# A change to a kernel

A Trainium2 kernel in raw Bass. Each change is traced through the code before it is run; then its result is given, and at the end why.

## The inputs

From the reference program:

~~~python
kernel_name = 'mk_flamingo_gated_d2_seqx_r8_b8f67b'
~~~

The reference program's inputs, by name, type and shape:

~~~text
x: float32 [4, 256, 256]
ctx_2048: float32 [4, 1601, 256]
g_xattn: float32 [2]
g_ffn: float32 [2]
L0_xattn_ln_w: float32 [256]
L0_xattn_ln_b: float32 [256]
L0_xattn_wq: float32 [2048, 256]
L0_xattn_wq_scale: float32 []
L0_xattn_q_in_scale: float32 [256]
L0_xattn_wqx: float32 [2048, 256]
L0_xattn_wqx_scale: float32 []
L0_xattn_qx_in_scale: float32 [256]
L0_xattn_wk: float32 [1024, 256]
L0_xattn_wk_scale: float32 []
L0_xattn_k_in_scale: float32 [256]
L0_xattn_wv: float32 [1024, 256]
L0_xattn_wv_scale: float32 []
L0_xattn_v_in_scale: float32 [256]
L0_xattn_w_kv_x: float32 [2048, 256]
L0_xattn_qln_w: float32 [128]
L0_xattn_qln_b: float32 [128]
L0_xattn_kln_w: float32 [128]
L0_xattn_kln_b: float32 [128]
L0_xattn_qxln_w: float32 [128]
L0_xattn_qxln_b: float32 [128]
L0_xattn_kxln_w: float32 [128]
L0_xattn_kxln_b: float32 [128]
L0_xattn_wproj: float32 [256, 4096]
L0_xattn_proj_w_scale: float32 []
L0_xattn_proj_in_scale: float32 []
L0_xattn_proj_smooth: float32 [4096]
L0_ffn_Wg: float32 [8, 256]
L0_ffn_W1: float32 [8, 128, 256]
L0_ffn_W2: float32 [8, 256, 128]
L0_ffn_W3: float32 [8, 128, 256]
L0_ffn_bias: float32 [8]
L1_xattn_Wq: float32 [256, 256]
L1_xattn_Wk: float32 [256, 256]
L1_xattn_Wv: float32 [256, 256]
L1_ffn_pweight: float32 [256, 256, 4]
L1_ffn_nweight: float32 [256, 256, 4]
L1_ffn_exps: float32 [4]
L1_ffn_bexps: float32 [4]
L1_ffn_mask_weight: float32 [4]
L1_ffn_scale: float32 [1]
L1_ffn_pbias: float32 [256, 4]
L1_ffn_nbias: float32 [256, 4]
L1_ffn_biasscale: float32 [1]
~~~

## The kernel

This version passes the check below. Parts that the changes do not touch are left out, as marked.

~~~python
import itertools
from contextlib import ExitStack
import concourse.bass as bass
from concourse import mybir
F32 = mybir.dt.float32
BF16 = mybir.dt.bfloat16
I16 = mybir.dt.int16
ALU = mybir.AluOpType
ACT = mybir.ActivationFunctionType
AX = mybir.AxisListType
P = 128
B, S, H = 4, 256, 256
SC = 1601
IC = H // P
NT = B * S // P
TB = S // P
D = 128
G = 8
HPG = 2
NQ = TB * HPG
KT = (SC + P - 1) // P
TAIL = SC - (KT - 1) * P
NGB = G * B
SELFC = KT * P
PCOLS = SELFC + S
KC = SC + S
KCOLS = KC + 2
KTILES = KT + TB
HALVES = ((0, 1024), (1024, PCOLS))
WCOLS = 2 * HPG * D + 4 * D
CQ, CQX, CK, CKX, CV, CVX = 0, 256, 512, 640, 768, 896
STAGE = 2 * IC * SC + 4 * IC * S
# ... lines 33 to 40 left out
ROUND_F8 = 1.5 * 2.0 ** 20
LEAST_BITS, ROUND_BITS = 0x3C80, 0x0A40
# ... lines 43 to 51 left out
REST = (B - 1) * S
COLS = ["ln_w", "ln_b", "s_q", "s_qx", "s_k", "s_v"]
DCOLS = ["qln_w", "qln_b", "qxln_w", "qxln_b", "kxln_w", "kxln_b", "kln_w", "kln_b"]
SCAL = ["wq", "wqx", "wk", "wv", "pw", "pin", "gx0", "gx1", "gf0", "gf1", "scale", "bscale"]
# ... lines 56 to 58 left out
SEMS = """
x_in x_rest const_in w_in0 w_in1 ctx_in0 ctx_in1 ctx_in2 w_out wq_out ctx_out xq_out0 xq_out1
ident_zero ident_done mhalf_done w_sum w_cent gate_tanh consts_ready
ln_stats ln_aggr ln_eps ln_rs ln_out xw_turned xw_done
w_hi w_hi_pool w_lo_dve w_lo_pool ctx_hi ctx_lo_dve ctx_lo_pool
xq_scaled xq_step xq_done
ld_k ld_q ld_v ld_xq rs_row rs_in0 rs_in1
pa_full k_sq k_bias k_lo sums_out ssq_out kr_pow rst_out v_hi v_lo st_done mv_done rs_pow nm_done normed
q_hi q_t32 q_lo pw_in pw_last pw_hi pw_lo acc_done
bank_full mm negmax exp_s sum_read p_pad p_hi p_lo s_hi s_lo
pt0_in0 pt0_in1 pt1_in0 pt1_in1 tv_done pv_free clipped y_exp y_mag y_add yq_done
# ... lines 70 to 81 left out
def w_view(t, c0):
    if c0 < CK:
        at, width, c = 2 * 2 * IC * D, 2 * HPG * D, c0
    elif c0 < CV:
        at, width, c = 0, 2 * D, c0 - CK
    else:
        at, width, c = 2 * 2 * IC * D + 2 * IC * 2 * HPG * D, 2 * D, c0 - CV
    return t[:, at:at + 2 * IC * width].rearrange("p (a i c) -> p a i c", a=2, i=IC)[:, :, :, c:]
def build(nc, A, out):
    m = Mem()
    whole = ExitStack()
    with whole:
        s = {n: whole.enter_context(nc.semaphore(n)) for n in SEMS}
        m.A, m.out = A, out
        m.w_split = nc.dram_tensor("w_split", (G, P, 2 * IC * WCOLS), BF16, kind="Internal").ap()
        m.context_d = nc.dram_tensor("context_d", (B, P, 2 * IC * SC), BF16, kind="Internal").ap()
        m.inputs_d = nc.dram_tensor("inputs_d", (B, P, 4 * IC * S), BF16, kind="Internal").ap()
        m.rs_d = nc.dram_tensor("rs_d", (2, SQN, SQW), F32, kind="Internal").ap()
        allocate(nc, m, whole)
        block = whole.enter_context(nc.Block())
# ... lines 102 to 106 left out
def allocate(nc, m, whole):
    def sb(ctx, name, shape, dt):
        return ctx.enter_context(nc.sbuf_tensor(name, shape, dt))
    def ps(name, shape, dt):
        return whole.enter_context(nc.psum_tensor(name, shape, dt))
    m.x = sb(whole, "x", [P, NT, H], F32)
    m.ident = sb(whole, "ident", [P, P], F32)
    m.mhalf = sb(whole, "mhalf", [P, 64], F32)
    m.cols = sb(whole, "cols", [P, len(COLS) * IC], F32)
    m.dcols = sb(whole, "dcols", [P, len(DCOLS)], F32)
    m.scal = sb(whole, "scal", [P, len(SCAL)], F32)
    m.gate = sb(whole, "gate", [P, 4], F32)
    m.rank = sb(whole, "rank", [P, NT, NE], F32)
    m.ones = sb(whole, "ones", [P, R], F32)
    m.rsmc = sb(whole, "rsmc", [P, 2 * G * HPG], F32)
    m.st = sb(whole, "st", [P, NT, 6], F32)
    m.mv = sb(whole, "mv", [P, NT, 2], F32)
# ... lines 124 to 129 stand in the diff
    m.pv = ps("pv", [P, 512], F32)
    m.pa = ps("pa", [P, 512], F32)
    with ExitStack() as attn:
# ... lines 133 to 135 left out
        m.rin = sb(attn, "rin", [P, 4 * IC], F32)
        m.win = sb(attn, "win", [P, 4 * IC], F32)
        with ExitStack() as c:
# ... lines 139 to 155 stand in the diff
            m.stage = [sb(c, f"stage{i}", [P, STAGE], BF16) for i in range(2)]
            m.wsb = sb(c, "wsb", [P, 2 * IC * WCOLS], BF16)
# ... lines 158 to 168 left out
            m.S32 = [sb(c, f"S32_{i}", [P, PCOLS], F32) for i in range(2)]
# ... lines 170 to 172 left out
            m.PB = [sb(c, f"PB{i}", [P, 2 * PCOLS], BF16) for i in range(2)]
# ... lines 174 to 195 left out
        with ExitStack() as c:
# ... lines 197 to 204 left out
            m.route = {n: sb(c, "r_" + n, [P, NT, NE], F32) for n in (
                "ex", "sig", "s1", "eq", "key", "oh", "oh2", "ew")}
# ... lines 207 to 215 left out
            stg = [sb(c, "l1_ctx0", [P, IC, 2, SC], BF16), None]
            qb = [sb(c, "QB0", [P, HQ, S], BF16), None]
# ... lines 218 to 237 left out
            m.OS = [sb(c, f"l1_O{i}", [P, S], F32) for i in range(2)]
            m.den = sb(c, "l1_den", [P, TB, 4], F32)
            m.att = sb(c, "l1_att", [P, TB, 4, D1], F32)
        with ExitStack() as c:
            stg[1] = sb(c, "l1_ctx1", [P, IC, 2, SC], BF16)
            qb[1] = sb(c, "QB1", [P, HQ, S], BF16)
            kt[1] = sb(c, "KT1_1", [P, HQ, KT * P], BF16)
            v1[1] = sb(c, "V1_1", [P, KT, NH1, VC], F32)
            m.P1 = [sb(c, f"P1_{i}", [P, 4 * S], F32) for i in range(4)]
        m.stg, m.QB, m.KT1, m.V1 = stg, qb, kt, v1
def col(m, n, ic):
    at = COLS.index(n) * IC + ic
    return m.cols[:, at:at + 1]
def dcol(m, n):
    return m.dcols[:, DCOLS.index(n):DCOLS.index(n) + 1]
def sc(m, n):
# ... lines 254 to 260 stand in the diff
    return m.rawh[:, :, c0 % 512:c0 % 512 + width]
def split_weights(m, g, c0, width):
    if g == 0:
        return w_view(m.wsb, c0)[:, :, :, 0:width]
    if g == 1:
        return w_view(m.wo, c0)[:, :, :, 0:width]
    if c0 < CK:
        return m.woh.rearrange("p (a i c) -> p a i c", a=2, i=IC)[:, :, :, c0:c0 + width]
    at = (c0 - CK) // 256 * 1024
    return m.woh[:, at:at + 1024].rearrange("p (a i c) -> p a i c", a=2, i=IC)[:, :, :, c0 % 256:c0 % 256 + width]
# ... lines 271 to 291 left out
PIECES = ((0, 0, SC), (1, 0, 801), (1, 801, SC))
def ctx_half(m, b, ic):
    o = 2 * ic * SC
    return m.stage[b % 2][:, o:o + 2 * SC].rearrange("p (a s) -> p a s", a=2)
def ctx_piece(m, b, i):
    ic, a, z = PIECES[i]
    if i == 0:
        raw = m.stage[b % 2][:, 2 * SC:4 * SC].bitcast(F32)
# ... lines 300 to 303 left out
    else:
        raw = m.stage[b % 2][:, 4 * SC:4 * SC + 2 * (z - a)].bitcast(F32)
    return raw, ctx_half(m, b, ic)[:, :, a:z]
# ... lines 307 to 318 stand in the diff
    if keys and g > 2:
        wait_split(e, s, g - 1, False)
# ... lines 321 to 339 left out
def sp_load_piece(e, m, s, b, i, part):
    ic, a, z = PIECES[i]
    if part == 0:
        if i == 0 or b == 3:
            e.wait_ge(s["pa_full"], made(first_of(2) - 4 + b, "V3"))
# ... lines 345 to 351 left out
        s[f"ctx_in{i}"], 16)
# ... lines 353 to 360 stand in the diff
        e.wait_ge(s["ctx_lo_dve"], 2 * IC)
        e.wait_ge(s["ctx_lo_pool"], 2 * IC if b < 2 else pieces_before(b + 1, 0))
# ... lines 363 to 373 stand in the diff
    e.dma_start(m.x[:, 0:TB, :], x[:, 0:TB, :]).then_inc(s["x_in"], 16)
# ... lines 375 to 386 left out
def pool_layernorm(e, m, s, k, eps, a=0, b=NT):
    e.wait_ge(s["ln_aggr"], k + 1)
    e.tensor_scalar(m.rs[:, a:b], m.mv[:, a:b, 1], eps, None, ALU.add).then_inc(s["ln_eps"], 1)
    e.wait_ge(s["ln_eps"], k + 1)
    e.tensor_tensor(m.rs[:, a:b], m.rs[:, a:b], m.mhalf[:, 0:b - a], ALU.pow).then_inc(s["ln_rs"], 1)
def pool_both_norms(e, m, s, k, a, b):
    e.wait_ge(s["ln_aggr"], k + 1)
# ... lines 394 to 403 stand in the diff
    wait_weights(e, s, g, c0)
# ... lines 405 to 408 left out
    for ic in range(IC):
# ... lines 410 to 412 left out
        e.tensor_tensor(out[:, 1, ic, :], raw[:, ic, :], out[:, 0, ic, :], ALU.subtract).then_inc(s["w_lo_pool"], 1)
def pool_context_low(e, m, s, b, ic):
    out = ctx_half(m, b, ic)
    e.wait_ge(s["ctx_hi"], IC * b + ic + 1)
    e.tensor_tensor(out[:, 1, 1024:], m.cf[ic][:, 1024:], out[:, 0, 1024:], ALU.subtract).then_inc(s["ctx_lo_pool"], 1)
def pool_piece_low(e, m, s, b, i):
    raw, out = ctx_piece(m, b, i)
    e.wait_ge(s["ctx_hi"], pieces_before(b, i) + 1)
    e.tensor_tensor(out[:, 1, :], raw, out[:, 0, :], ALU.subtract).then_inc(s["ctx_lo_pool"], 1)
# ... lines 422 to 448 left out
def dve_normalise(e, m, s, k, x, out, a=0, b=NT):
    e.wait_ge(s["ln_aggr"], k + 1)
    e.wait_ge(s["ln_rs"], k + 1)
    for t in range(a, b):
        i = e.tensor_scalar(out[:, t, :], x[:, t, :], m.mv[:, t, 0:1], m.rs[:, t:t + 1], ALU.subtract, ALU.mult)
# ... lines 454 to 457 left out
def dve_sum_weights(e, m, s, g):
    keys = raw_weights(m, g, CK, 2 * D)
    wait_weights(e, s, g, CK)
    for ic in range(IC):
        i = e.tensor_reduce(m.wsum[g % 2][:, ic, :], keys[:, ic, :].rearrange("p (k d) -> p k d", k=2), AX.X, ALU.add)
    i.then_inc(s["w_sum"], 1)
def dve_centre_weights(e, m, s, g):
    e.wait_ge(s["w_sum"], g + 1)
    for ic in range(IC):
        keys = raw_weights(m, g, CK, 2 * D)[:, ic, :].rearrange("p (k d) -> p k d", k=2)
        i = e.scalar_tensor_tensor(keys, m.wsum[g % 2][:, ic, :].unsqueeze(2).broadcast_to([P, 2, D]), -1.0 / D, keys,
                                   ALU.mult, ALU.add)
    i.then_inc(s["w_cent"], 1)
def dve_weights_low(e, m, s, g, k):
    c0, width, n = parts_of(g)[k]
    out, raw = split_weights(m, g, c0, width), raw_weights(m, g, c0, width)
    for ic in range(IC):
        e.wait_ge(s["w_hi"], parts_before(g) + IC * k + ic + 1)
        if n is None:
            e.tensor_tensor(out[:, 1, ic, :], raw[:, ic, :], out[:, 0, ic, :], ALU.subtract).then_inc(s["w_lo_dve"], 1)
            continue
        e.scalar_tensor_tensor(out[:, 1, ic, :], raw[:, ic, :], m.win[:, n * IC + ic:n * IC + ic + 1], out[:, 0, ic, :],
                               ALU.mult, ALU.subtract).then_inc(s["w_lo_dve"], 1)
def dve_context_low(e, m, s, b, ic):
    out = ctx_half(m, b, ic)
    e.wait_ge(s["ctx_hi"], IC * b + ic + 1)
# ... lines 484 to 517 stand in the diff
    e.wait_ge(s["x_in"], 16)
    dve_statistics(e, m, s, 0, m.x, 0, TB)
    e.wait_ge(s["const_in"], 64)
    for n, (kind, ws, _, _) in enumerate(KINDS):
        at = COLS.index("s_" + kind) * IC
        e.tensor_scalar(m.win[:, n * IC:(n + 1) * IC], m.cols[:, at:at + IC], sc(m, ws), None, ALU.mult)
    e.reciprocal(m.rin[:, :], m.cols[:, 2 * IC:6 * IC]).then_inc(s["consts_ready"], 1)
# ... lines 525 to 528 left out
    for ic in range(IC):
# ... lines 530 to 543 left out
def act_weights_high(e, m, s, g, k):
    c0, width, n = parts_of(g)[k]
    out, raw = split_weights(m, g, c0, width), raw_weights(m, g, c0, width)
# ... lines 547 to 551 left out
    for ic in range(IC):
# ... lines 553 to 555 left out
        e.activation(out[:, 0, ic, :], raw[:, ic, :], ACT.Copy, scale=m.win[:, n * IC + ic:n * IC + ic + 1]).then_inc(
            s["w_hi"], 1)
def act_mean_weights(e, m, s, g):
# ... lines 559 to 561 left out
    for ic, k in itertools.product(range(IC), range(2)):
        at = slice(k * D, (k + 1) * D)
        i = e.activation(out[:, 1, ic, at], keys[:, ic, at], ACT.Copy, scale=-1.0 / D,
# ... lines 565 to 569 left out
    for ic, k in itertools.product(range(IC), range(2)):
        at = slice(k * D, (k + 1) * D)
# ... lines 572 to 576 left out
def act_piece_high(e, m, s, b, i):
    raw, out = ctx_piece(m, b, i)
    e.wait_ge(s[f"ctx_in{i}"], 32 * (b - 1) + (0 if i == 2 else 32))
    if i:
# ... lines 581 to 595 stand in the diff
    e.activation(m.gate[:, :], m.scal[:, at:at + 4], ACT.Tanh).then_inc(s["gate_tanh"], 1)
    e.wait_ge(s["consts_ready"], 1)
    act_weights_high(e, m, s, 0, 0)
    act_weights_high(e, m, s, 0, 1)
    act_scaled_inputs(e, m, s, 0)
    act_context_high(e, m, s, 0, 0)
    act_scaled_inputs(e, m, s, 1)
    act_context_high(e, m, s, 0, 1)
    act_weights_high(e, m, s, 0, 2)
    act_scaled_inputs(e, m, s, 2)
    act_weights_high(e, m, s, 0, 3)
    act_scaled_inputs(e, m, s, 3)
def pe_turn_normed(e, m, s, rest):
    if rest == 0:
        e.wait_ge(s["ident_done"], 1)
    e.wait_ge(s["ln_out"], rest + 1)
    for ic in range(IC):
        for t in range(*((TB, NT) if rest else (0, TB))):
            at = TB * P * IC + ic * REST + (t - TB) * P if rest else ic * S + t * P
            i = e.transpose(m.score[:, at:at + P], m.xn[:, t, ic * P:(ic + 1) * P], m.ident[:, :])
# ... lines 616 to 634 left out
BIAS = (SELF0 + S, SC)
XEND = SELFC - HALVES[1][0]
def batch_of(it):
    return it % 2 if it < PAIRS else it // G
def group_of(it):
    return it // 2 if it < PAIRS else it % G
def first_of(b):
    return b if b < 2 else G * b
# ... lines 643 to 647 left out
    at = ORDER.index(what)
# ... lines 649 to 654 left out
def ctx_op(m, it, part, ic, a, b):
    o = (2 * ic + part) * SC
    return m.stage[batch_of(it) % 2][:, o + a:o + b]
def xq_op(m, it, kind, ic, a, b):
    o = 2 * IC * SC + (kind * IC + ic) * S
    return m.stage[batch_of(it) % 2][:, o + a:o + b]
# ... lines 661 to 667 left out
    at = SLOT[what] - 3
    if it >= NGB:
        it, at = it - 1, SLOT["PR"]
    elif at < 0:
        it, at = it - 1, at + len(SLOTS)
# ... lines 673 to 676 left out
    before = SLOTS[at][-1]
# ... lines 678 to 693 left out
def sp_attention(e, m, s):
# ... lines 695 to 733 left out
    def turn_p(n, h):
# ... lines 735 to 744 left out
            e.wait_ge(s["tv_done"], 2 * (k - 2) + h + 1)
        e.dma_start_transpose(m.PT[k % 2][:, 2 * a // P:2 * b // P, (n % 2) * P:(n % 2 + 1) * P],
# ... lines 747 to 755 stand in the diff
            sp_reload(e, m, s)
        turn_p(4 * it - 1, 0)
# ... lines 758 to 763 left out
        for b, i in PIECES_AT.get(it, ()):
            sp_load_piece(e, m, s, b, i, 0)
            sp_load_piece(e, m, s, b, i, 1)
        if it in INPUTS_AT:
# ... lines 768 to 781 left out
        if it < NGB:
            load_projection(it - 1)
# ... lines 784 to 792 stand in the diff
        turn_p(4 * it + 2, 0)
        turn_p(4 * it + 2, 1)
# ... lines 795 to 797 left out
def pool_attention(e, m, s):
    def query_norm(it, i):
# ... lines 800 to 804 left out
        e.tensor_scalar(m.ars[i][:, :], m.amv[i][:, :, 1], EPS5, 1.0, ALU.add, ALU.mult).then_inc(s["rs_pow"], 1)
# ... lines 806 to 809 left out
    def query_low(it, i):
# ... lines 811 to 818 left out
        e.tensor_tensor(m.QT[it % 2][:, kind, 1, :], m.t32[:, :], m.QT[it % 2][:, kind, 0, :],
                        ALU.subtract).then_inc(s["q_lo"], 1)
# ... lines 821 to 829 left out
    def projection_low(i):
# ... lines 831 to 833 left out
        e.tensor_tensor(m.wpb[:, 1, :], raw_projection(m, i), m.wpb[:, 0, :], ALU.subtract).then_inc(s["pw_lo"], 1)
    def split_self(n):
        if not 0 <= n < 4 * NGB:
            return
        hi = m.PB[n % 2][:, 2 * HALVES[1][0] + XEND:HALVES[1][0] + PCOLS]
        lo = m.PB[n % 2][:, HALVES[1][0] + PCOLS + XEND:2 * PCOLS]
        p = m.S32[n % 2][:, SELFC:PCOLS]
# ... lines 841 to 847 left out
        e.tensor_tensor(lo, p, hi, ALU.subtract).then_inc(s["s_lo"], 1)
    def add_magnitudes(k):
# ... lines 850 to 854 left out
        e.tensor_tensor(m.yt[:, :], m.yq[k % 2][:, :], m.ym[k % 2][:, :], ALU.add).then_inc(s["y_add"], 1)
    def take_magnitudes(k):
        if not 0 <= k < 2 * NGB:
            return
        it, pr = k // 2, k % 2
# ... lines 860 to 862 left out
            e.wait_ge(s["pa_full"], made(it - 2 + LAG, "PR"))
# ... lines 864 to 869 stand in the diff
                e.memset(m.S32[i][:, SC:SELFC], 0.0).then_inc(s["p_pad"], 1)
# ... lines 871 to 880 left out
        if it == -1:
            pool_split_weights(e, m, s, 1, 0)
            pool_round_end(e, m, s, 4)
# ... lines 884 to 886 left out
        for b, i in SPLIT_AT.get(it, ())[0:1]:
            pool_piece_low(e, m, s, b, i)
        key_norm(it + 1)
        if it == -1:
            pool_round_end(e, m, s, 5)
        split_self(4 * it + 1)
        add_magnitudes(2 * it - 2)
# ... lines 894 to 899 stand in the diff
            pool_layernorm(e, m, s, 2, EPS5, 0, EARLY)
# ... lines 901 to 903 left out
def dve_attention(e, m, s):
    def keys_low(it, i):
# ... lines 906 to 911 left out
        if i == 3:
            if it < 2:
                bias, hi, lo = m.dcols[:, 5:8:2], kk[:, 0, SC::KC - SC + 1], kk[:, 1, SC::KC - SC + 1]
                e.tensor_scalar(hi, bias, float(D) ** -0.5, None, ALU.mult).then_inc(s["k_bias"], 1)
                e.wait_ge(s["k_bias"], it + 1)
                e.scalar_tensor_tensor(lo, bias, float(D) ** -0.5, hi, ALU.mult, ALU.subtract)
            e.scalar_tensor_tensor(kk[:, 1, a:SC], bank[:, 0:SC - a], dcol(m, "kxln_w"), kk[:, 0, a:SC], ALU.mult,
                                   ALU.subtract)
            e.scalar_tensor_tensor(kk[:, 1, SC + 1:b + 1], bank[:, SC - a:b - a], dcol(m, "kln_w"), kk[:, 0, SC + 1:b + 1],
                                   ALU.mult, ALU.subtract).then_inc(s["k_lo"], 1)
            return
        e.scalar_tensor_tensor(kk[:, 1, a:b], bank[:, 0:b - a], dcol(m, "kxln_w"), kk[:, 0, a:b], ALU.mult,
                               ALU.subtract).then_inc(s["k_lo"], 1)
    def values_low(it, i):
# ... lines 926 to 930 left out
        if i < 3:
            e.tensor_tensor(flat(vv[:, 1, 4 * i:4 * i + 4, :]), bank[:, :], flat(vv[:, 0, 4 * i:4 * i + 4, :]),
                            ALU.subtract).then_inc(s["v_lo"], 1)
            return
        e.tensor_tensor(flat(vv[:, 1, 12:14, :]), bank[:, 0:256], flat(vv[:, 0, 12:14, :]), ALU.subtract)
        e.tensor_tensor(vv[0:TAIL, 1, 14, :], bank[0:TAIL, 256:384], vv[0:TAIL, 0, 14, :],
                        ALU.subtract).then_inc(s["v_lo"], 1)
# ... lines 938 to 952 left out
    def squares_out(it):
# ... lines 954 to 959 left out
        e.tensor_scalar(m.ssc[0:SQW, :].rearrange("p (g t) -> p g t", g=SQG), sums, D * EPS5, None,
                        ALU.add).then_inc(s["ssq_out"], 1)
    def projected(i):
        if not 0 <= i < NGB:
            return
        b, g = batch_of(i), group_of(i)
# ... lines 966 to 969 left out
        else:
            e.wait_ge(s["acc_done"], i)
            e.tensor_tensor(acc, bank[:, :], acc, ALU.add).then_inc(s["acc_done"], 1)
# ... lines 973 to 975 left out
        it, par = n // 4, n % 2
        a, b, at, key = ((0, 1024, 0, 0), (1024, SC, 1024, 1024), (SELF0, SELF0 + S, SELFC, SC))[piece]
# ... lines 978 to 991 left out
    def offset(n):
# ... lines 993 to 998 left out
        for kind in range(2):
            c, top = m.score[:, BIAS[kind]:BIAS[kind] + 1], m.mx[par][:, kind:kind + 1]
            i = e.scalar_tensor_tensor(m.nmx[par][:, kind:kind + 1], top, c, c, ALU.add, ALU.subtract, reverse1=True)
        i.then_inc(s["negmax"], 1)
    def p_lo(n, h):
# ... lines 1004 to 1009 left out
        e.scalar_tensor_tensor(m.PB[n % 2][:, lo:lo + b - a], m.S32[n % 2][:, a:b], m.rsum[n % 2][:, 1:2],
                               m.PB[n % 2][:, 2 * a:a + b], ALU.mult, ALU.subtract).then_inc(s["p_lo"], 1)
# ... lines 1012 to 1029 left out
    def exponents(k):
# ... lines 1031 to 1036 left out
        e.tensor_scalar(m.ye[:, :].bitcast(I16), y[:, :].bitcast(I16), 0x7F80, None,
                        ALU.bitwise_and).then_inc(s["y_exp"], 1)
        e.wait_ge(s["y_exp"], k + 1)
        e.tensor_scalar(m.ym[k % 2][:, :].bitcast(I16), m.ye[:, :].bitcast(I16), LEAST_BITS, ROUND_BITS, ALU.max,
                        ALU.add).then_inc(s["y_mag"], 1)
    for it in range(-1, NGB + LAG - 1):
# ... lines 1043 to 1062 left out
        if it == NGB:
# ... lines 1064 to 1066 left out
            for stage in range(len(ROUTER_STAGES)):
                dve_router(e, m, s, 0, stage)
# ... lines 1069 to 1073 left out
        keys_low(it + 1, 2)
        if it == -1:
# ... lines 1076 to 1081 stand in the diff
            dve_round_add(e, m, s, 4)
        p_lo(4 * it, 0)
# ... lines 1084 to 1096 left out
        if it == -1:
            dve_round_start(e, m, s, 5)
# ... lines 1099 to 1112 left out
        if it == -1:
            dve_round_start(e, m, s, 6)
# ... lines 1115 to 1121 left out
        if it == NGB:
            e.wait_ge(s["l1w_hi"], 1)
            e.tensor_tensor(m.w1[:, 1, :, :], l1_raw(m), m.w1[:, 0, :, :], ALU.subtract).then_inc(s["l1w_lo"], 1)
        invert(4 * it + 2)
        scaled(4 * it + 3, 1)
        scaled(4 * it + 3, 2)
        values_low(it + 1, 3)
# ... lines 1129 to 1134 stand in the diff
        elif 0 <= it < SPLITS:
            dve_weights_low(e, m, s, it // 2 + 2, 4)
# ... lines 1137 to 1148 left out
def act_attention(e, m, s):
    def keys_high(it, i):
# ... lines 1151 to 1157 left out
        c = min(b, SC)
        e.activation(kk[:, 0, a:c], bank[:, 0:c - a], ACT.Copy, scale=dcol(m, "kxln_w"))
        if c < b:
            e.activation(kk[:, 0, c + 1:b + 1], bank[:, c - a:b - a], ACT.Copy, scale=dcol(m, "kln_w"))
# ... lines 1162 to 1176 left out
    def query_norm(it, i):
# ... lines 1178 to 1183 left out
        for k in range(NQ):
            a = e.activation(m.kn[i][:, k * D:(k + 1) * D], bank[:, k * D:(k + 1) * D], ACT.Identity,
                             bias=m.anm[i][:, k:k + 1], scale=m.ars[i][:, k:k + 1])
        a.then_inc(s["normed"], 1)
    def query_full(it, i):
# ... lines 1189 to 1195 left out
        e.activation(m.t32[:, :], bank_of(m, f"TQ{i}")[:, :], ACT.Identity, scale=dcol(m, w + "_w"),
# ... lines 1197 to 1221 left out
    def exponentials(n):
# ... lines 1223 to 1228 left out
        x, own = m.S32[par][:, 0:SC], m.S32[par][:, SELFC:PCOLS]
        e.activation(x, x, ACT.Exp, bias=m.nmx[par][:, 1:2], accum_out=m.sums[par][:, 1:2])
        e.activation(own, own, ACT.Exp, bias=m.nmx[par][:, 0:1], accum_out=m.sums[par][:, 0:1]).then_inc(s["exp_s"], 1)
    def p_hi(n, h):
# ... lines 1233 to 1238 left out
        e.activation(m.PB[n % 2][:, 2 * a:a + b], m.S32[n % 2][:, a:b], ACT.Copy, scale=m.rsum[n % 2][:, 1:2]).then_inc(
            s["p_hi"], 1)
    for it in range(-1, NGB + LAG - 1):
        if it == 0:
            e.wait_ge(s["p_pad"], 4)
            e.wait_ge(s["w_lo_dve"], 16)
# ... lines 1245 to 1252 stand in the diff
            act_context_high(e, m, s, 1, 0)
        if it <= NGB:
# ... lines 1255 to 1260 left out
        if it == -1:
            act_scaled_inputs(e, m, s, 4)
        exponentials(4 * it)
# ... lines 1264 to 1269 stand in the diff
            act_scaled_inputs(e, m, s, 5)
        p_hi(4 * it, 0)
# ... lines 1272 to 1276 left out
        for b, i in SPLIT_AT.get(it, ())[0:1]:
# ... lines 1278 to 1285 left out
        if it == -1:
            act_scaled_inputs(e, m, s, 6)
# ... lines 1288 to 1304 left out
        query_full(it + 1, 1)
        for b, i in SPLIT_AT.get(it, ())[1:]:
# ... lines 1307 to 1312 stand in the diff
        norms_out(it + 1)
        exponentials(4 * it + 2)
# ... lines 1315 to 1322 left out
        if it == -1:
            act_scaled_inputs(e, m, s, 7)
# ... lines 1325 to 1329 left out
def pe_attention(e, m, s):
# ... lines 1331 to 1333 left out
    def keys(it, i):
# ... lines 1335 to 1338 left out
        if i == 0:
# ... lines 1340 to 1346 left out
            elif it == first_of(batch_of(it)):
                e.wait_ge(s["ctx_lo_pool"], pieces_before(batch_of(it) + 1, 0))
        a, b = i * 512, min((i + 1) * 512, SC)
        for n, (ic, part, w) in enumerate(inner):
            r = e.matmul(bank[:, 0:b - a], wk[:, w, ic, D:2 * D], ctx_op(m, it, part, ic, a, b), start=(n == 0),
                         stop=(n == 5))
# ... lines 1353 to 1359 stand in the diff
        r.then_inc(s["pa_full"], 1)
    def squares(it):
# ... lines 1362 to 1382 left out
    def values(it, i):
# ... lines 1384 to 1398 left out
                                 start=(n == 0), stop=(n == 5))
# ... lines 1400 to 1406 stand in the diff
                             start=(n == 0), stop=(n == 3))
            for n, (ic, part, w) in enumerate(inner):
                r = e.matmul(bank[0:TAIL, 2 * D:3 * D], ctx_op(m, it, part, ic, SC - TAIL, SC), wv[:, w, ic, D:2 * D],
                             start=(n == 0), stop=(n == 5))
        r.then_inc(s["pa_full"], 1)
    def queries(it, i):
# ... lines 1413 to 1415 left out
        wait_bank(e, s, it, f"Q{i}")
# ... lines 1417 to 1429 stand in the diff
                r = e.matmul(bank[:, tt * 256:(tt + 1) * 256], xq_op(m, it, kind, ic, tt * P, (tt + 1) * P),
# ... lines 1431 to 1462 left out
    def scores(n, half):
        if not 0 <= n < 4 * NGB:
            return
        it, q = n // 4, n % 4
# ... lines 1467 to 1475 left out
        parts = ((1, 0, 512, 0), (1, 512, 1024, 512)) if half == 0 else (
            (1, 1024, 1536, 1024), (1, 1536, SC + 1, 1536), (0, SC + 1, KCOLS, SELF0))
        for kind, a, b, at in parts:
            for k, (qp, kp) in enumerate(THREE):
                i = e.matmul(m.score[:, at:at + b - a], qt[:, kind, qp, q * P:(q + 1) * P], kk[:, kp, a:b],
# ... lines 1481 to 1485 left out
        it = k // 2
# ... lines 1487 to 1505 left out
    for it in range(-1, NGB + LAG - 1):
# ... lines 1507 to 1577 left out
    at = slice(part * WIDE // 2, (part + 1) * WIDE // 2)
# ... lines 1579 to 1598 left out
def dve_raw_low(e, m, s, k):
    _, hi, lo = raw_parts(m)[k]
    e.wait_ge(s["wp_hi"], k + 1)
    e.tensor_tensor(lo, m.raw[k % 2][:, :], hi, ALU.subtract).then_inc(s["wp_lo"], 1)
def dve_add_projected(e, m, s, part):
# ... lines 1604 to 1607 left out
    e.scalar_tensor_tensor(flat(m.x[:, a:b, :]), flat(m.acc[:, a:b, :]), m.gate[:, 0:1], flat(m.x[:, a:b, :]), ALU.mult,
                           ALU.add).then_inc(s["proj_added"], 1)
# ... lines 1610 to 1621 left out
    for j, ic in enumerate(halves):
# ... lines 1623 to 1630 left out
def dve_turned_low(e, m, s, k):
    e.wait_ge(s["ln2_x32"], k + 1)
    e.tensor_tensor(turned_tokens(m.f_xT[:, 1, :, :], k), turned_tokens(m.f_x32, k), turned_tokens(m.f_xT[:, 0, :, :], k),
                    ALU.subtract).then_inc(s["ln2_lo"], 1)
# ... lines 1635 to 1640 left out
        for ic in range(IC):
# ... lines 1642 to 1644 left out
def act_gate(e, m, s, part):
    a, b = ROUTES[part]
    e.wait_ge(s["gate_full"], part + 1)
    e.activation(flat(m.route["ex"][:, a:b, :]), m.tb[part][:, 0:(b - a) * NE], ACT.Exp,
                 scale=-1.0).then_inc(s["gate_exp"], 1)
# ... lines 1650 to 1671 left out
        then(e.tensor_scalar(t["ex"], t["ex"], 1.0, None, ALU.add))
# ... lines 1673 to 1699 left out
        for k, (ic, a, b) in enumerate((ic, a, b) for ic in range(IC) for a, b in THREE):
# ... lines 1701 to 1722 left out
def act_up(e, m, s, n):
# ... lines 1724 to 1727 left out
    e.activation(m.f_th[i][:, :], m.score[:, 2 * i * 512:(2 * i + 1) * 512], ACT.Tanh, scale=0.5).then_inc(s["f_tanh"], 1)
# ... lines 1729 to 1735 left out
def dve_up(e, m, s, n):
# ... lines 1737 to 1740 left out
    e.scalar_tensor_tensor(th[:, :], th[:, :], 1.0, h1, ALU.add, ALU.mult).then_inc(s["f_mid"], 1)
# ... lines 1742 to 1750 left out
def dve_turn(e, m, s, n):
    i = n % 2
    e.wait_ge(s["g_hi"], n + 1)
    e.tensor_tensor(m.f_gT[i][:, 1, :], m.tb[0][:, :], m.f_gT[i][:, 0, :], ALU.subtract).then_inc(s["g_lo"], 1)
def dve_down(e, m, s, n):
# ... lines 1756 to 1759 left out
    e.scalar_tensor_tensor(m.x[:, t, :], m.pv[:, 0:H], m.gate[:, 2:3], m.x[:, t, :], ALU.mult,
                           ALU.add).then_inc(s["f_added"], 1)
# ... lines 1762 to 1788 left out
def act_feed_forward(e, m, s):
    for n in range(1, FFN_STEPS):
# ... lines 1791 to 1798 left out
        if n in (8, 9):
            i = n - 8
            e.wait_ge(s["praw_in"], 16 * (i + 1))
            e.activation(m.praw[i][:, :], m.praw[i][:, :], ACT.Tanh, scale=0.5).then_inc(s["fw_tanh"], 1)
        if n == 10:
            e.wait_ge(s["const_in"], 64 + 48)
            e.activation(m.b_coef[:, :], m.b_bits[:, 2, :], ACT.Exp, scale=-1.0).then_inc(s["fw_coef"], 1)
# ... lines 1806 to 1842 left out
    for what, at, first in (("norm_start", 40, 0), ("norm_end", 45, 1)):
# ... lines 1844 to 1915 left out
def pool_prepare(e, m, s, b, what, c):
    if what == "norm_start":
        e.wait_ge(s["xmv_done"], b + 1)
        e.tensor_scalar(m.l1_rs[:, :], m.l1_mv[:, :, 1], EPS5, None, ALU.add).then_inc(s["xrs_eps"], 1)
        e.wait_ge(s["xrs_eps"], b + 1)
        e.tensor_tensor(m.l1_rs[:, :], m.l1_rs[:, :], m.mhalf[:, 0:TB], ALU.pow).then_inc(s["xrs_done"], 1)
    elif what == "product":
# ... lines 1923 to 1925 left out
        e.tensor_scalar(rr, ss, 1.0 / D1, EPS6, ALU.mult, ALU.add).then_inc(s["l1_rr0"], 1)
# ... lines 1927 to 1939 left out
def dve_prepare(e, m, s, b, what, c):
# ... lines 1941 to 1961 left out
    elif what == "turn_x":
        e.wait_ge(s["xT_hi"], TB * b + c + 1)
        e.tensor_tensor(m.l1_xT[:, 1, :, :].rearrange("p i t -> p (i t)"), x_bank(m, b)[:, 0:IC * P],
                        m.l1_xT[:, 0, :, :].rearrange("p i t -> p (i t)"), ALU.subtract).then_inc(s["xT_lo"], 1)
    elif what == "product":
# ... lines 1967 to 1973 left out
        e.tensor_reduce(m.l1_ss[k % 3][0:rows, :], m.l1_sq[0:rows, :].rearrange("p (h d) -> p h d", d=D1),
                        AX.X, ALU.add).then_inc(s["l1_ss"], 1)
    elif what == "stack":
# ... lines 1977 to 1990 left out
        e.tensor_tensor(part[1], twice, part[0], ALU.subtract).then_inc(s["stack_up"], 1)
def dve_ffn_weights(e, m, s, k):
    bits, coef, raw, pb, bias = m.b_bits, m.b_coef, m.praw[0], m.b_pb, m.l1_ffn_b
    top = float(2 ** NBITS - 1)
    if k == 0:
        e.wait_ge(s["fw_coef"], 1)
        e.tensor_scalar(coef[:, :], coef[:, :], 1.0, None, ALU.add).then_inc(s["fw_step"], 1)
# ... lines 1998 to 2002 left out
        e.tensor_scalar(coef[:, :], coef[:, :], sc(m, "scale"), 0.5, ALU.mult, ALU.mult).then_inc(s["fw_step"], 1)
    elif k == 1:
        e.wait_ge(s["fw_tanh"], 2)
        e.tensor_tensor(raw[:, :], raw[:, :], m.praw[1][:, :], ALU.subtract).then_inc(s["fw_step"], 1)
# ... lines 2007 to 2011 left out
    elif k == 3:
        e.wait_ge(s["fw_step"], 6)
        e.tensor_reduce(flat(m.b_w32[:, :, :]), raw[:, :].rearrange("p (w n) -> p w n", n=NBITS), AX.X,
                        ALU.add).then_inc(s["fw_step"], 1)
# ... lines 2016 to 2020 left out
    elif k == 5:
        e.wait_ge(s["const_in"], 64 + 48)
        e.tensor_tensor(pb[:, :, :], pb[:, :, :], m.b_nb[:, :, :], ALU.subtract).then_inc(s["fw_step"], 1)
# ... lines 2024 to 2027 left out
    elif k == 7:
        e.wait_ge(s["fw_step"], 10)
        e.tensor_reduce(bias[:, :], pb[:, :, :], AX.X, ALU.add).then_inc(s["fw_step"], 1)
    elif k == 8:
# ... lines 2032 to 2034 left out
        e.tensor_scalar(bias[:, :], bias[:, :], top, ROUND_INT, ALU.mult, ALU.add).then_inc(s["fw_step"], 1)
        e.wait_ge(s["fw_step"], 13)
        e.tensor_scalar(bias[:, :], bias[:, :], ROUND_INT, 1.0 / top, ALU.subtract, ALU.mult).then_inc(s["fw_step"], 1)
# ... lines 2038 to 2045 left out
def dve_last(e, m, s, b, what):
# ... lines 2047 to 2058 left out
    elif what == "split":
# ... lines 2060 to 2063 left out
        e.tensor_tensor(lo, bank[:, :], hi, ALU.subtract).then_inc(s["last_lo"], 1)
    else:
# ... lines 2066 to 2068 left out
        e.scalar_tensor_tensor(m.x[:, n, :], product_bank(m, b, t), m.gate[:, 3:4], m.x[:, n, :], ALU.mult,
                               ALU.add).then_inc(s["last_mul"], 1)
        e.wait_ge(s["last_mul"], n + 1)
        e.tensor_tensor(m.x[:, n, :], m.x[:, n, :], m.l1_ffn_b[:, :], ALU.add).then_inc(s["last_add"], 1)
# ... lines 2073 to 2077 left out
        for ic in range(IC):
# ... lines 2079 to 2086 left out
    for k, (ic, a, w) in enumerate((ic, a, w) for ic in range(IC) for a, w in THREE):
# ... lines 2088 to 2090 left out
def dve_layer1(e, m, s):
    def copied(b, hq):
# ... lines 2093 to 2096 left out
        e.tensor_copy(m.OS[h % 2][:, :], m.pv[:, 0:S]).then_inc(s["l1_os"], 1)
    def third(b, hq):
# ... lines 2099 to 2107 left out
        e.scalar_tensor_tensor(xs, m.att[:, :, :, :].rearrange("p t h d -> p t (h d)"), m.gate[:, 1:2], xs, ALU.mult,
                               ALU.add).then_inc(s["l1_added"], 1)
    for n in range(B * L1T + 2):
# ... lines 2111 to 2119 left out
        for done in range(B - 1):
            norm, scale, turn, _, product = last_turns(done)
# ... lines 2122 to 2149 left out
def act_layer1(e, m, s):
    def exponentials(b, u, half):
# ... lines 2152 to 2161 left out
        if u % L1U < L1U - 1:
            e.activation(pr[:, :], bank, ACT.Exp, scale=float(D1) ** -0.5).then_inc(s["l1_exp"], 1)
        else:
            e.activation(pr[0:TAIL, :].rearrange("p (h t) -> p h t", h=2)[:, :, 0:S],
                         bank[0:TAIL, :].rearrange("p (h t) -> p h t", h=2)[:, :, 0:S], ACT.Exp,
                         scale=float(D1) ** -0.5).then_inc(s["l1_exp"], 1)
# ... lines 2168 to 2187 left out
        for ic in range(IC):
            i = e.transpose(bank[:, ic * P:(ic + 1) * P], m.l1_xn[:, c, ic * P:(ic + 1) * P], m.ident[:, :])
        i.then_inc(s["xt_full"], 1)
    elif what in PARTS:
# ... lines 2192 to 2225 left out
def pe_layer1(e, m, s):
# ... lines 2227 to 2251 left out
    def times_v(b, u, tt):
# ... lines 2253 to 2264 left out
        for j in range(4):
            at = (2 * (j % 2) + tt) * S
            r = e.matmul(m.pv[j * R:j * R + VC, 0:S], m.V1[p][0:rows, t, 4 * hq + j, :],
                         probabilities(m, n, j // 2)[0:rows, at:at + S], start=(t == 0), stop=(t == KT - 1),
# ... lines 2269 to 2331 left out
    pe_layer1(e, m, s)
def kernel(**inputs):
# ... lines 2334 to 2340 stand in the diff
        A[name] = nc.dram_tensor("in_" + name, a.shape, mybir.dt.from_np(a.dtype), kind="ExternalInput").ap()
    out = nc.dram_tensor("out_0", (B * S, H), F32, kind="ExternalOutput").ap()
    build(nc, A, out)
    r = run_bass_kernel_spmd(nc, [arrays], core_ids=[0])
    return np.asarray(r.results[0]["out_0"]).reshape(B, S, H)
def layout(np, v):
# ... lines 2347 to 2351 left out
    out["x"] = a["x"].reshape(B * S, H)
    out["ctxT"] = np.ascontiguousarray(chunked(a["ctx_2048"].reshape(B * SC, H).T).reshape(P, IC, B, SC))
# ... lines 2354 to 2362 left out
    names = ["ln_w", "ln_b", "q_in_scale", "qx_in_scale", "k_in_scale", "v_in_scale"]
# ... lines 2364 to 2385 left out
~~~

## The check

Each version is built for the chip and then run in the instruction-level simulator with its race detector on. The run must end, and the outputs must be finite and agree with the reference within bounds. A version can fail by a data race, a semaphore race, a deadlock, NaN or inf, wrong values, a read of memory that it has not written, or a refusal by the build. The simulator fills memory that was never written with NaN and refuses most reads of bytes that still belong to an earlier tile.

## Change 1, to the kernel above

~~~diff
--- before.py
+++ after.py
@@ -124,6 +124,10 @@
     m.rs = sb(whole, "rs", [P, NT], F32)
     m.l1_ffn_w = sb(whole, "l1_ffn_w", [P, 2, IC, H], BF16)
     m.l1_ffn_b = sb(whole, "l1_ffn_b", [P, H], F32)
+    m.xr = sb(whole, "xr", [P, IC, REST], F32)
+    m.ex = sb(whole, "ex", [P, IC, S], BF16)
+    m.y32 = sb(whole, "y32", [P, IC, S], F32)
+    m.xq = [sb(whole, f"xq{i}", [P, IC, S], BF16) for i in range(2)]
     m.score = ps("score", [P, 4 * 512], F32)
     m.tbs = ps("tb", [P, 2 * 512], F32)
     m.tb = [m.tbs[:, i * 512:(i + 1) * 512] for i in range(2)]
@@ -139,17 +143,15 @@
             sb(c, "free_start", [P, BEFORE], BF16)
             m.wf = [sb(c, "wf0", [P, IC, WCOLS], F32), None]
             sb(c, "free_keys", [P, 2 * 2 * NQ * P + 2 * KCOLS - 2 * IC * WCOLS], BF16)
-            m.mag = sb(c, "mag", [P, IC, REST], F32)
-            m.y32 = sb(c, "y32", [P, IC, REST], F32)
-            m.ex = sb(c, "ex", [P, IC, REST], BF16)
+            sb(c, "free_scores", [P, 2 * PCOLS], F32)
             m.cf = [sb(c, "cf0", [P, SC], F32), None]
             m.xn = sb(c, "xn", [P, NT, H], F32)
             sb(c, "free_values", [P, RSC + KTILES * D - SC - NT * H], F32)
             m.cf[1] = sb(c, "cf1", [P, SC], F32)
             sb(c, "free_prob", [P, PCOLS - SC], F32)
-            m.xq = [sb(c, f"xq{i}", [P, IC, REST], BF16) for i in range(2)]
-            sb(c, "free_prob1", [P, 2 * PCOLS - 2 * IC * REST], BF16)
-            m.xw = sb(c, "xw", [P, IC, NT * P], F32)
+            sb(c, "free_prob1", [P, 2 * PCOLS], BF16)
+            m.xw = sb(c, "xw", [P, IC, S], F32)
+            sb(c, "free_turned", [P, IC, NT * P - S], F32)
             m.wf[1] = sb(c, "wf1", [P, IC, WCOLS], F32)
             m.wo = sb(c, "wo", [P, 2 * IC * WCOLS], BF16)
         with ExitStack() as c:
@@ -254,7 +256,8 @@
     return m.scal[:, SCAL.index(n):SCAL.index(n) + 1]
 def flat(t):
     return t.rearrange("p a b -> p (a b)")
-QUANT = (1, 2, 0, 3, 1, 2, 0, 3)
+QUANT = (1, 2, 0, 3)
+LATE = {12: (8, 9), 13: (10, 11), 16: (12,), 17: (13,), 18: (14,), 19: (15,)}
 def raw_weights(m, g, c0, width):
     if g < 2:
         return m.wf[g][:, :, c0:c0 + width]
@@ -307,12 +310,12 @@
 def pieces_before(b, i):
     return 2 * IC + len(PIECES) * (b - 2) + i
 def quantised(m, j):
-    if j >= 4:
+    if j >= 8:
         return m.xq[j % 2][:, :, :]
-    at = 2 * IC * SC + QUANT[j] * IC * S
-    return m.stage[0][:, at:at + IC * S].rearrange("p (i s) -> p i s", i=IC)
-def tokens_of(j):
-    return (0, S) if j < 4 else (S, B * S)
+    at = 2 * IC * SC + QUANT[j % 4] * IC * S
+    return m.stage[j // 4][:, at:at + IC * S].rearrange("p (i s) -> p i s", i=IC)
+def tokens_of(m, j):
+    return m.xw[:, :, :] if j < 4 else m.xr[:, :, (j // 4 - 1) * S:j // 4 * S]
 def sp_load_weights(e, m, s, g):
     e.dma_start(m.wf[g][:, :, :], m.A["w_all"][g]).then_inc(s[f"w_in{g}"], 16)
 def sp_load_half(e, m, s, g, keys):
@@ -353,8 +356,8 @@
 def sp_load_inputs(e, m, s, b):
     if b == 3:
         e.wait_ge(s["ctx_lo_pool"], pieces_before(b + 1, 0))
-    e.wait_ge(s["xq_out0"], 96)
-    e.wait_ge(s["xq_out1"], 96)
+    e.wait_ge(s["xq_out0"], 32 * (b - 1))
+    e.wait_ge(s["xq_out1"], 32 * (b - 1))
     e.dma_start(m.stage[b % 2][:, 2 * IC * SC:], m.inputs_d[b]).then_inc(s["ld_xq"], 16)
 def sp_store_context(e, m, s, b, k):
     if k == 0:
@@ -363,11 +366,9 @@
     e.dma_start(m.context_d[b][:, k * SC:(k + 1) * SC], m.stage[b % 2][:, k * SC:(k + 1) * SC]).then_inc(s["ctx_out"], 16)
 def sp_store_inputs(e, m, s, j):
     e.wait_ge(s["xq_done"], j + 1)
-    at = QUANT[j] * IC * S
-    for b in range(1, B):
-        to = m.stage[1][:, 2 * IC * SC:] if b == 1 else m.inputs_d[b]
-        e.dma_start(to[:, at:at + IC * S].rearrange("p (i s) -> p i s", i=IC),
-                    quantised(m, j)[:, :, (b - 1) * S:b * S]).then_inc(s[f"xq_out{j % 2}"], 16)
+    at = QUANT[j % 4] * IC * S
+    e.dma_start(m.inputs_d[j // 4][:, at:at + IC * S].rearrange("p (i s) -> p i s", i=IC),
+                quantised(m, j)).then_inc(s[f"xq_out{j % 2}"], 16)
 def sp_prologue(e, m, s):
     A = m.A
     x = A["x"].rearrange("(t p) d -> p t d", p=P)
@@ -394,10 +395,12 @@
     e.tensor_scalar(m.rs[:, a:b], m.mv[:, a:b, 1], 1.0 + EPS5, EPS5 * EPS5, ALU.mult, ALU.add).then_inc(s["ln_eps"], 1)
     e.wait_ge(s["ln_eps"], k + 1)
     e.tensor_tensor(m.rs[:, a:b], m.rs[:, a:b], m.mhalf[:, 0:b - a], ALU.pow).then_inc(s["ln_rs"], 1)
+def pool_round_add(e, m, s, j):
+    e.wait_ge(s["xq_step"], 4 * j + 3)
+    e.tensor_tensor(m.y32[:, :, :], quantised(m, j), m.ex[:, :, :], ALU.add).then_inc(s["xq_step"], 1)
 def pool_round_end(e, m, s, j):
-    a, b = tokens_of(j)
     e.wait_ge(s["xq_step"], 4 * j + 4)
-    e.tensor_tensor(quantised(m, j), m.y32[:, :, 0:b - a], m.mag[:, :, 0:b - a], ALU.subtract).then_inc(s["xq_done"], 1)
+    e.tensor_tensor(quantised(m, j), m.y32[:, :, :], m.ex[:, :, :], ALU.subtract).then_inc(s["xq_done"], 1)
 def pool_split_weights(e, m, s, g, part):
     c0 = (CKX, CVX)[part]
     out, raw = split_weights(m, g, c0, D), raw_weights(m, g, c0, D)
@@ -484,34 +487,31 @@
     e.tensor_tensor(out[:, 1, 0:1024], m.cf[ic][:, 0:1024], out[:, 0, 0:1024], ALU.subtract).then_inc(
         s["ctx_lo_dve"], 1)
 def dve_round_start(e, m, s, j):
-    y, (a, b) = quantised(m, j), tokens_of(j)
-    ex, mag = m.ex[:, :, 0:b - a], m.mag[:, :, 0:b - a]
+    y, ex = quantised(m, j), m.ex[:, :, :].bitcast(I16)
     e.wait_ge(s["xq_scaled"], j + 1)
     e.tensor_scalar(y, y, FP8_MAX, -FP8_MAX, ALU.min, ALU.max).then_inc(s["xq_step"], 1)
     e.wait_ge(s["xq_step"], 4 * j + 1)
-    e.tensor_scalar(ex.bitcast(I16), y.bitcast(I16), 0x7F80, None, ALU.bitwise_and).then_inc(s["xq_step"], 1)
-    e.wait_ge(s["xq_step"], 4 * j + 2)
     if j:
         e.wait_ge(s["xq_done"], j)
-    e.tensor_scalar(mag, ex, 2.0 ** -6, ROUND_F8, ALU.max, ALU.mult).then_inc(s["xq_step"], 1)
+    e.tensor_scalar(ex, y.bitcast(I16), 0x7F80, None, ALU.bitwise_and).then_inc(s["xq_step"], 1)
+    e.wait_ge(s["xq_step"], 4 * j + 2)
+    e.tensor_scalar(ex, ex, LEAST_BITS, ROUND_BITS, ALU.max, ALU.add).then_inc(s["xq_step"], 1)
 def dve_round_add(e, m, s, j):
-    a, b = tokens_of(j)
     e.wait_ge(s["xq_step"], 4 * j + 3)
-    e.tensor_tensor(m.y32[:, :, 0:b - a], quantised(m, j), m.mag[:, :, 0:b - a], ALU.add).then_inc(s["xq_step"], 1)
+    e.tensor_tensor(m.y32[:, :, :], quantised(m, j), m.ex[:, :, :], ALU.add).then_inc(s["xq_step"], 1)
 def dve_round_end(e, m, s, j):
-    a, b = tokens_of(j)
     e.wait_ge(s["xq_step"], 4 * j + 4)
-    e.tensor_tensor(quantised(m, j), m.y32[:, :, 0:b - a], m.mag[:, :, 0:b - a], ALU.subtract).then_inc(s["xq_done"], 1)
+    e.tensor_tensor(quantised(m, j), m.y32[:, :, :], m.ex[:, :, :], ALU.subtract).then_inc(s["xq_done"], 1)
 def dve_round(e, m, s, j):
     dve_round_start(e, m, s, j)
     dve_round_add(e, m, s, j)
     dve_round_end(e, m, s, j)
 def dve_norm_weighted(e, m, s, rest, ic):
-    a, b = (S, B * S) if rest else (0, S)
+    width = REST if rest else S
     at = TB * P * IC + ic * REST if rest else ic * S
     e.wait_ge(s["xw_turned"], IC * (rest + 1))
-    e.tensor_scalar(m.xw[:, ic, a:b], m.score[:, at:at + b - a], col(m, "ln_w", ic), col(m, "ln_b", ic), ALU.mult,
-                    ALU.add).then_inc(s["xw_done"], 1)
+    e.tensor_scalar((m.xr if rest else m.xw)[:, ic, :], m.score[:, at:at + width], col(m, "ln_w", ic), col(m, "ln_b", ic),
+                    ALU.mult, ALU.add).then_inc(s["xw_done"], 1)
 def dve_prologue(e, m, s):
     for t in m.tb:
         e.memset(t[:, :], 0.0)
@@ -581,15 +581,14 @@
         e.wait_ge(s["ctx_lo_pool"], pieces_before(b, 1))
     e.copy(out[:, 0, :], raw).then_inc(s["ctx_hi"], 1)
 def act_scaled_inputs(e, m, s, j):
-    a, b = tokens_of(j)
     if j in (0, 4):
         e.wait_ge(s["xw_done"], 2 if j == 0 else 4)
-    if j >= 6:
-        e.wait_ge(s[f"xq_out{j % 2}"], 48)
-    n = QUANT[j]
-    e.activation(quantised(m, j)[:, 0, :], m.xw[:, 0, a:b], ACT.Copy, scale=m.rin[:, n * IC:n * IC + 1])
-    e.activation(quantised(m, j)[:, 1, :], m.xw[:, 1, a:b], ACT.Copy,
-                 scale=m.rin[:, n * IC + 1:n * IC + 2]).then_inc(s["xq_scaled"], 1)
+    if j >= 10:
+        e.wait_ge(s[f"xq_out{j % 2}"], 16 * (j // 2 - 4))
+    n, x = QUANT[j % 4], tokens_of(m, j)
+    for ic in range(IC):
+        i = e.activation(quantised(m, j)[:, ic, :], x[:, ic, :], ACT.Copy, scale=m.rin[:, n * IC + ic:n * IC + ic + 1])
+    i.then_inc(s["xq_scaled"], 1)
 def act_prologue(e, m, s):
     e.wait_ge(s["const_in"], 64)
     at = SCAL.index("gx0")
@@ -747,9 +746,9 @@
                               m.PB[n % 2][:, 2 * a:2 * b]).then_inc(s[f"pt{h}_in{n % 2}"], 16)
     for it in range(-1, NGB + LAG - 1):
         if it == -1:
-            sp_store_inputs(e, m, s, 4)
-            sp_store_inputs(e, m, s, 5)
             sp_store_weights(e, m, s, 1)
+        for j in LATE.get(it - 1, ()):
+            sp_store_inputs(e, m, s, j)
         if it == 0:
             sp_small(e, m, s)
         if it == NGB - 1:
@@ -784,9 +783,6 @@
         if it == NGB - 1:
             load_projection(NGB - 1)
         row_in(it + 1)
-        if it == -1:
-            for j in range(6, 8):
-                sp_store_inputs(e, m, s, j)
         turn_p(4 * it + 1, 1)
         if 3 * G <= it < 3 * G + 2:
             sp_raw_up(e, m, s, it - 3 * G, 1)
@@ -864,6 +860,9 @@
         e.tensor_tensor(out[:, :, pr * 256:(pr + 1) * 256], m.yt[:, :].rearrange("p (k c) -> p k c", k=2),
                         m.ym[pr][:, :].rearrange("p (k c) -> p k c", k=2), ALU.subtract).then_inc(s["yq_done"], 1)
     for it in range(-1, NGB + LAG - 1):
+        for j in LATE.get(it - 1, ())[1:2]:
+            pool_round_add(e, m, s, j)
+            pool_round_end(e, m, s, j)
         if it == 0:
             e.wait_ge(s["xq_done"], 8)
             for i in range(2):
@@ -894,6 +893,9 @@
         for b, i in SPLIT_AT.get(it, ())[1:]:
             pool_piece_low(e, m, s, b, i)
         query_low(it + 1, 1)
+        for j in LATE.get(it, ())[0:1]:
+            pool_round_add(e, m, s, j)
+            pool_round_end(e, m, s, j)
         if it == -1:
             pool_round_end(e, m, s, 6)
         if it == NGB - 1:
@@ -1076,6 +1078,8 @@
             dve_sum_weights(e, m, s, 1)
             dve_centre_weights(e, m, s, 1)
         offset(4 * it + 1)
+        for j in LATE.get(it, ())[0:1]:
+            dve_round_start(e, m, s, j)
         query_stats(it + 1, 1)
         if it == -1:
             dve_round_start(e, m, s, 4)
@@ -1129,6 +1133,8 @@
         if it == -1:
             dve_round(e, m, s, 7)
         offset(4 * it + 3)
+        for j in LATE.get(it, ())[1:2]:
+            dve_round_start(e, m, s, j)
         if 0 <= it < SPLITS and it % 2 == 0:
             dve_weights_low(e, m, s, it // 2 + 2, 1)
             dve_weights_low(e, m, s, it // 2 + 2, 2)
@@ -1245,8 +1251,7 @@
             e.wait_ge(s["w_lo_pool"], 8)
             e.wait_ge(s["ctx_lo_dve"], 2 * IC)
             e.wait_ge(s["ctx_lo_pool"], 2 * IC)
-            e.wait_ge(s["xq_out0"], 96)
-            e.wait_ge(s["xq_out1"], 96)
+            e.wait_ge(s["xq_done"], 8)
         p_hi(4 * it - 1, 0)
         keys_high(it + 1, 0)
         if it == -1:
@@ -1264,6 +1269,8 @@
         if it == NGB - 1:
             act_raw_high(e, m, s, 0)
         query_full(it + 1, 0)
+        for j in LATE.get(it, ())[0:1]:
+            act_scaled_inputs(e, m, s, j)
         keys_high(it + 1, 2)
         if it == -1:
             act_weights_high(e, m, s, 1, 0)
@@ -1307,6 +1314,8 @@
             act_piece_high(e, m, s, b, i)
         if 0 <= it < SPLITS:
             act_weights_high(e, m, s, it // 2 + 2, 3 * (it % 2))
+        for j in LATE.get(it, ())[1:2]:
+            act_scaled_inputs(e, m, s, j)
         if 0 <= it < SPLITS and it % 2 == 0:
             act_centre_weights(e, m, s, it // 2 + 2)
         values_high(it + 1, 2)
@@ -1353,7 +1362,8 @@
         if i == 3:
             if it == 0:
                 e.wait_ge(s["w_lo_dve"], 4)
-                e.wait_ge(s["xq_done"], 2)
+            if it < 2:
+                e.wait_ge(s["xq_done"], 4 * it + 2)
             for n, (ic, w) in enumerate(own):
                 r = e.matmul(bank[:, b - a:b - a + S], wk[:, w, ic, 0:D], xq_op(m, it, 2, ic, 0, S), start=(n == 0),
                              stop=(n == 3))
@@ -1400,7 +1410,8 @@
         else:
             if it == 0:
                 e.wait_ge(s["w_lo_dve"], 8)
-                e.wait_ge(s["xq_done"], 4)
+            if it < 2:
+                e.wait_ge(s["xq_done"], 4 * it + 4)
             for tt in range(TB):
                 for n, (ic, w) in enumerate(own):
                     e.matmul(bank[:, tt * D:(tt + 1) * D], xq_op(m, it, 3, ic, tt * P, (tt + 1) * P), wv[:, w, ic, 0:D],
@@ -1417,13 +1428,12 @@
         if it == 0:
             e.wait_ge(s["w_lo_dve"], (2, 6)[i])
             e.wait_ge(s["xq_done"], (1, 3)[i])
+        elif it == 1:
+            e.wait_ge(s["xq_done"], (5, 7)[i])
         elif i == 0:
             if new_group(it):
                 e.wait_ge(s["ld_q"], 16 * (groups_taken(it) - 1))
-            if it == 1:
-                e.wait_ge(s["xq_out0"], 96)
-                e.wait_ge(s["xq_out1"], 96)
-            elif it == first_of(batch_of(it)):
+            if it == first_of(batch_of(it)):
                 e.wait_ge(s["ld_xq"], 16 * (batch_of(it) - 1))
         for tt in range(TB):
             for n, (ic, w) in enumerate(own):
@@ -2334,7 +2344,7 @@
     import numpy as np
     import concourse.bacc as bacc
     from concourse.bass_utils import run_bass_kernel_spmd
-    nc = bacc.Bacc("TRN2", target_bir_lowering=False, num_devices=1)
+    nc = bacc.Bacc("TRN2", target_bir_lowering=False, num_devices=1, dynamic_dma_scratch_size=1024)
     arrays, A = {}, {}
     for name, a in layout(np, inputs).items():
         arrays["in_" + name] = a
~~~

### Trace

1. Hunks in order.
- Whole-kernel buffers xr (6144 B), ex (1024 B), y32 (2048 B), xq (2 x 1024 B) are added; mag, old ex/y32/xq become free_* spacers; xw shrinks to one batch.
- QUANT has 4 entries; LATE schedules jobs 8 to 15; `quantised` and `tokens_of` use j//4.
- `sp_load_inputs` waits 32*(b-1); `sp_store_inputs` stores one batch per job.
- `pool_round_add` is new; rounding uses ex through I16; `dve_norm_weighted` writes xw or xr.
- `act_scaled_inputs` waits on xq_out from j = 10.
- SP, Pool, DVE and ACT loops gain LATE calls; SP loses its stores of jobs 4 to 7.
- ACT at it 0 and the PE waits use xq_done; the DMA scratch becomes 1024.

2. Space. The whole-kernel growth is 6144 + 1024 + 2048 + 2048 = 11264 B. The scratch falls from the 16 KiB that the Trainium skill's SBUF page gives to 1024 B, freeing 15360 B if the builder honours the argument. PCOLS = 13*128 + 256 = 1920. free_scores is 2*1920*4 = 15360 B, equal to mag 6144 + y32 6144 + ex 3072. The free_prob1 sum is again 2*PCOLS elements, and xw plus free_turned still holds IC*NT*P words. Offsets inside the scope stay put, and the total falls by 4096 B.

3. Rounding arithmetic. 2^-6 in bf16 is exponent 121, 121*128 = 0x3C80, which is LEAST_BITS. Multiplying by 1.5*2^20 adds 20*128 = 0xA00 and the mantissa bit 0x40, so ROUND_BITS is 0x0A40. Masked y has no mantissa, so the integer addition gives the same magnitude. The operands are far below 2^24, where VectorE's fp32 arithmetic is exact. ex is written whole before its in-place update, which waits on 4*j+2.

4. Batch 1 placement. Jobs 4 to 7 read xr[:, :, 0:256] and fill stage[1]. xr is written by the two rest instructions; job 4 waits `xw_done` 4. Slots for j = 4..7 are 1, 2, 0, 3. PE at it 1 waits xq_done 5 for kind 1, 7 for kind 0, 6 for kind 2 and 8 for kind 3. Each matches job order; it 0 keeps 1, 3, 2, 4.

5. Stores and reuse. Job 8 is batch 2 (xr columns 0 + S..2S), job 12 batch 3. Job 10 waits xq_out0 >= 16*(5-4) = 16, the store of 8; job 15 waits xq_out1 >= 16*(7-4) = 48, the stores of 9, 11 and 13. Loading batch 2 waits 32 on each, jobs 8, 10 and 9, 11; batch 3 waits 64, all. DMA counts reach their full multiples before reuse. SP's stores of 10 and 11 come at it = 14 and precede `if it in INPUTS_AT`; the values of INPUTS_AT are left out, so a load placed too early cannot be excluded or shown.

6. Could the new queue order deadlock? SP at it 13 stores 8 and 9 before `turn_p(4 * it - 1, 0)`. Job 9 needs Pool's round at the top of it 13, which needs DVE's start(9) after offset(51) at it 12, which needs ACT's scaled(9) in it 12. None of these printed steps needs turn_p(51, 0). ACT scaled(10) in it 13 needs the store of 8, already at SP's top of it 13. No cycle appears.

7. WAR on ex and y32. DVE start(9) waits `xq_done` 9 before it writes ex, and Pool's end(8) read ex and y32 before that count. Pool add(9) waits 39, produced after that wait. These buffers are ordered if end(8) itself begins only after add(8).

8. Is that so? The count before job 8 is 32. DVE start(8) makes 33, 34, 35. Pool add(8) waits 35 and should make 36. Pool end(8) executes `e.wait_ge(s["xq_step"], 4 * j + 4)`, that is 36. DVE start(9) opens with `e.wait_ge(s["xq_scaled"], j + 1)` and then the clip, which also increments xq_step. The wait on `xq_done` 9 stands after the clip, not before it.

9. So the 36th increment may come from add(8) on Pool or from the clip of job 9 on DVE. In the old code, DVE made all four increments of every job, so its queue order fixed which came first. The new add on Pool removes that. If the clip lands first, end(8) may read y32 while add(8) is still writing it. The Trainium skill's GPSIMD page says a Pool instruction starts on a core as soon as that core ends its share, and that completion gates only waiters.

10. Does another line order clip(9) after add(8)? ACT scaled(9) has j < 10, so it waits on no store, and it follows query_full(13, 1), not Pool's query_low(13, 1). DVE reaches start(9) after offset(51). Its scaled(51) reuses S32[1], last read on Pool by split_self(49), which Pool issues before add(8); PB[1] and rsum[1] point to the same split. query_low(13, 1) feeds queries of the next iteration. No printed line puts add(8) ahead. Waits inside lines 978 to 1029 and 1099 to 1121 are left out and could only help by a Pool signal issued after add(8).

11. Other pairs. For jobs 10 and 11 at it 13 the shape repeats: scaled(11) waits the store of 9, not job 10, so clip(11) may supply the 44th increment that end(10) waits for. Across iterations, clip(10) stands after offset(53), whose S32[1] had to be released by split_self(51); that split appears to follow add(9) on Pool, though its position is left out. Jobs 12 to 15 are one per iteration and have the same slack. Jobs 4 to 7 keep their adds on DVE, whose queue is FIFO, and are unaffected.

12. Weighing. Space, values, slots, DMA counts and queue order close on the printed lines, apart from the hidden schedules. What remains open is xq_step, now incremented by Pool and DVE, where the wait of 36 can be met by either engine. The clip usually runs late, so numbers may come out right, but a detector of orderings should object. The forecast is a semaphore race at job 8's end, with hidden ordering the main reason it could still pass.

Verdict before the run: it fails with a semaphore race (chance of passing: 42 in 100).

### Result

The version failed with a semaphore race.

~~~text
SemaphoreRace: DVE (I-6514) increments semaphore 135:xq_step from 36 to 37 and is not ordered after Pool (I-2730)'s wait for it >= 36, which can be met by Pool (I-2728) (incremented it to 36) and also by this update: on hardware the wait may pass after either.
~~~

## Trying a fix

Steps 8 to 10 found it: Pool I-2730 is end(8) waiting for 36, Pool I-2728 is add(8), and DVE I-6514 is job 9's clip making 37. The `xq_done` wait must precede the clip; this also mends the pair of jobs 10 and 11.

~~~diff
--- before.py
+++ after.py
@@ -490,8 +490,8 @@
     y, ex = quantised(m, j), m.ex[:, :, :].bitcast(I16)
     e.wait_ge(s["xq_scaled"], j + 1)
+    if j:
+        e.wait_ge(s["xq_done"], j)
     e.tensor_scalar(y, y, FP8_MAX, -FP8_MAX, ALU.min, ALU.max).then_inc(s["xq_step"], 1)
     e.wait_ge(s["xq_step"], 4 * j + 1)
-    if j:
-        e.wait_ge(s["xq_done"], j)
     e.tensor_scalar(ex, y.bitcast(I16), 0x7F80, None, ALU.bitwise_and).then_inc(s["xq_step"], 1)
     e.wait_ge(s["xq_step"], 4 * j + 2)
~~~

`xq_done` reaches j only when job j-1's end completes, and that end passed its own wait for 4*j first. Every clip then follows that wait, on whichever engine the end runs. All counts and space totals stay. DVE already waited for the same count one instruction later, and nothing needs the clip in between, so no new deadlock arises. A second fault hidden behind the race, perhaps in the left-out INPUTS_AT, is the main risk. Chance of passing: 85 in 100.

The patched version passed the check.

The run confirms that the patched version passes the check; it was not run on a chip. The patch cures the fault, but the cause's "must precede the clip" is too strong: a DVE wait for `4 * j` on `xq_step` before the clip would also do. The wait used gives up the clip's overlap with the previous job's add and end. The pair of jobs 10 and 11 was not tested alone.

## Why change 1 failed

The deciding rule, in part from the message: an increment that could meet a wait in place of the intended one is safe when it is ordered after that wait or after the increments that the wait counted. Before the change, `dve_round_add` kept all four counts on DVE, whose queue is strict FIFO by the Trainium skill's PSUM page.

Whether a chip would suffer is not run and unclear. Both Pool instructions start at partition 0, so each core reads `y32` that it wrote itself, while the warning on the skill's GPSIMD page is of a read of what a different core wrote. Whether a core's own writes of `add(8)` have landed when its `end(8)` reads them is not shown here.

The trace in hindsight. Steps 8 to 10 decided it and hold. The result settles step 10's doubt: no left-out line supplies the missing order. Step 9's `may read y32 while add(8) is still writing it` holds between cores, but is not shown within one core, so harm stays open. Steps 5, 10 and 11 rested on left-out lines, and step 12's `The clip usually runs late` is a guess. The patched version passed, so the hidden load schedule of step 5 brought no second fault in the check, and step 11's like case, the 44th count, is gone with the first.

To carry over. When increments of one counter come from more than one engine, check for each wait whether another increment, such as the next job's first one, can supply the count in place of an intended one while it is ordered neither after the wait nor after the increments that the wait counted.
